# A change to a kernel

A Trainium2 kernel in raw Bass. Each change is traced through the code before it is run; then its result is given, and at the end why.

## The inputs

From the reference program:

~~~python
kernel_name = 'mk_flamingo_gated_d1_seqx_r4_33f162'
~~~

The reference program's inputs, by name, type and shape:

~~~text
x: float32 [4, 512, 512]
ctx_1024: float32 [4, 512, 256]
g_xattn: float32 [1]
g_ffn: float32 [1]
L0_xattn_in_proj_w: float32 [512, 256]
L0_xattn_conv_w: float32 [512, 4]
L0_xattn_conv_b: float32 [512]
L0_xattn_x_proj_w: float32 [48, 512]
L0_xattn_dt_proj_w: float32 [512, 16]
L0_xattn_dt_proj_b: float32 [512]
L0_xattn_A_log: float32 [512, 16]
L0_xattn_D: float32 [512]
L0_ffn_w1: float32 [2048, 512]
L0_ffn_g1: float32 [512]
L0_ffn_w2: float32 [2048, 512]
L0_ffn_g2: float32 [512]
L0_ffn_w3: float32 [512, 2048]
L0_ffn_g3: float32 [2048]
~~~

## The kernel

This version passes the check below. Parts that the changes do not touch are left out, as marked.

~~~python
from contextlib import ExitStack
import numpy as np
import concourse.bass as bass
from concourse import mybir
F32 = mybir.dt.float32
BF16 = mybir.dt.bfloat16
F16 = mybir.dt.float16
F8 = mybir.dt.float8e4
ALU = mybir.AluOpType
ACT = mybir.ActivationFunctionType
AX = mybir.AxisListType
P = 128
B, L, D = 4, 512, 512
DM, NS, DR, DC = 256, 16, 16, 4
H = 2048
ET = D // P
Q = 4
NH = NS // 4
KQ = B * ET
NT = B * L // P
LAG_F, LAG_G, LAG_O = ET, ET + 1, ET + 2
TAIL = KQ - LAG_F
EARLY = ET + 1
NB = 4
XB = 2
WB = 3
UB = ET + 2
AHEAD = ET + 1
WCH = 12
LEARLY = 5
LAST_FILL = 20
FILL = (4, 10, 4)
# ... lines 33 to 36 left out
ALPHA_AT = 12
TERN_AT = 7
ARTANH_HALF = 0.5493061443340549
# ... lines 40 to 47 stand in the diff
    jobs = [("winT", 0), ("winT", 1), ("xprojT", 0), ("dtwT", 0), ("ctxT", 0, 0), ("ctxT", 0, 1)]
    jobs += [("inproj", m) for m in range(ET)] + [("xproj", 0), ("dt", 0), ("dt", 1)]
    jobs += [("ctxT", 1, 0), ("ctxT", 1, 1), ("inproj", ET)]
    for k in range(KQ):
        b, et = divmod(k, ET)
        f, g = k - LAG_F, k - LAG_G
        for q in range(Q):
            s = Q * k + q
            if q == 0:
                if k + AHEAD < KQ:
                    jobs.append(("inproj", k + AHEAD))
                if et == ET - 1 and b + 1 < B:
                    jobs.append(("xproj", b + 1))
# ... lines 61 to 70 stand in the diff
                jobs += [("ctxT", b + 2, 0), ("ctxT", b + 2, 1)]
            if TERN_AT < s <= TERN_AT + WCH:
                jobs += [("wT", s - TERN_AT - 1, i) for i in range(4)]
            if q == 2 and f >= 0:
                jobs.append(("aT", f))
            if q == 3 and k == KQ - 1:
                jobs += gate_up(f, range(2)) + [("yzT", k)] + gate_up(f, [2, 3])
            elif q == 3 and f >= 0:
                jobs += gate_up(f, range(4))
# ... lines 80 to 82 left out
    for ft in range(TAIL, NT):
# ... lines 84 to 95 left out
def flamingo_block(nc, x, ctx_in, g_xattn, g_ffn, in_proj_w, conv_w, conv_b, x_proj_w, dt_proj_w, dt_proj_b,
                   A_log, D_skip, w1, g1, w2, g2, w3, g3, out):
    scratch = nc.dram_tensor("bc_scratch", [B, 2 * NS, L], F32).ap()
    with ExitStack() as ctx:
        def sb(name, shape, dt=F32):
            return ctx.enter_context(nc.sbuf_tensor(name, shape, dt))
        def psum(name, shape, dt=F32):
            return ctx.enter_context(nc.psum_tensor(name, shape, dt))
        def sem(name):
# ... lines 105 to 113 stand in the diff
        conv_col = sb("conv_col", [P, ET, DC])
        convb_col = sb("convb_col", [P, ET])
# ... lines 116 to 122 stand in the diff
        odd_inv = g1b[:, 0:24].rearrange("p (j m) -> p j m", m=3)
        g2b = sb("g2b", [P, D])
        g3b = sb("g3b", [P, H])
        w1T = sb("w1T", [P, ET, H], F8)
        w2T = sb("w2T", [P, ET, H], F8)
        w3T = sb("w3T", [P, H // P, D], F8)
# ... lines 129 to 132 left out
        alpha = sb("alpha", [P, 3])
        at_mask = sb("at_mask", [P, 3], mybir.dt.uint32)
        half_neg = sb("half_neg", [P, 1])
        minus_magic = sb("minus_magic", [P, 1])
        ctxT = sb("ctxT", [P, DM // P, L])
        u = sb("u", [P, UB, L])
        xdbl = sb("xdbl", [DR + 2 * NS, L])
        delta = sb("delta", [P, ND, L])
        dl_rep = sb("dl_rep", [P, 2, L])
        du = sb("du", [P, 2, L])
        bc_rep = sb("bc_rep", [P, 3, NH, L])
        dA = sb("dA", [P, 2, NH, L])
# ... lines 145 to 155 stand in the diff
        fsc = sb("fsc", [P, 4, 3])
        a12 = sb("a12", [P, 2, D])
        am = sb("am", [P, 2])
        aq = sb("aq", [P, 4, 2])
        deq = sb("deq", [P, 4, 2])
# ... lines 161 to 164 left out
        h_max = sb("h_max", [P, 2])
        h_pow = sb("h_pow", [P, 2])
        halves = sb("halves", [P, 2])
# ... lines 168 to 173 stand in the diff
        y_ps = psum("y_ps", [P, L])
        ld_ctx = sem("ld_ctx")
        ld_win = sem("ld_win")
        ld_wx = sem("ld_wx")
        dl_bc = sem("dl_bc")
        ld_small = sem("ld_small")
# ... lines 180 to 193 left out
        masks = sem("masks")
# ... lines 195 to 206 left out
        tap_diag = sem("tap_diag")
# ... lines 208 to 222 left out
        row_mean = sem("row_mean")
        row_square = sem("row_square")
# ... lines 225 to 229 left out
        fvar = sem("fvar")
        frstd = sem("frstd")
        fbias = sem("fbias")
        xn_done = sem("xn_done")
        a_mul = sem("a_mul")
        a_scale = sem("a_scale")
        a_quant = sem("a_quant")
        aT_done = sem("aT_done")
        silu_done = sem("silu_done")
        deq_done = sem("deq_done")
        up_done = sem("up_done")
# ... lines 241 to 246 left out
        alpha_done = sem("alpha_done")
# ... lines 248 to 263 left out
        def filled(eng, job):
            eng.wait_ge(full[RING[job] % NB], RING[job] // NB + 1)
# ... lines 266 to 293 left out
        def b_rep(b):
            return bc_rep[:, 2 * b % 3, :, :]
        def c_rep(b):
# ... lines 297 to 302 stand in the diff
            if b == B - 1:
                return g3b[:, :].rearrange("p (t d) -> p t d", d=D)
            words = (w1T, w2T, w3T)[b][:, :, :].rearrange("p a h -> p (a h)").bitcast(F32)
            return words.rearrange("p (t d) -> p t d", d=D)
        def hidden(ft):
            return h[:, :] if ft < TAIL else hb[:, ft - TAIL, :, :].rearrange("p a l -> p (a l)")
# ... lines 309 to 336 left out
        def _(sp):
# ... lines 338 to 342 left out
            sp.dma_start(hb[0:DR + 2 * NS, 1, 0, :], x_proj_w).then_inc(ld_wx, 16)
            sp.dma_start(hb[:, 2, 0, 0:ET * DR].rearrange("p (t r) -> p t r", r=DR),
                         dt_proj_w.rearrange("(t p) r -> p t r", p=P)).then_inc(ld_wx, 16)
            sp.dma_start(conv_col[:, :, :], conv_w.rearrange("(t p) c -> p t c", p=P)).then_inc(ld_small, 16)
            with nc.allow_non_contiguous_dma(reason="channel vectors as columns"):
                for col, vec in ((convb_col, conv_b), (dtb_col, dt_proj_b), (d_col, D_skip)):
                    sp.dma_start(col[:, :], vec.rearrange("(t p) -> p t", p=P)).then_inc(ld_small, 16)
# ... lines 350 to 390 left out
            def load_xt(k):
# ... lines 392 to 394 left out
                sp.dma_start(xt[:, k % 2, :], x[b, P * et:P * (et + 1), :]).then_inc(ld_xt[k % 2], 16)
# ... lines 396 to 411 left out
            for k in range(KQ):
                b, et = divmod(k, ET)
                for q in range(Q):
# ... lines 415 to 430 left out
                    if 13 <= s < 16:
                        g, dst = ((g1, g1b), (g2, g2b), (g3, g3b))[s - 13]
# ... lines 433 to 436 left out
                        sp.dma_start(dst[:, :], g.partition_broadcast(P)).then_inc(ld_g, 16)
# ... lines 438 to 459 left out
        def _(pool):
            g = nc.gpsimd
            n = [0]
            def link(ins):
                n[0] += 1
                ins.then_inc(pool_seq, 1)
                pool.wait_ge(pool_seq, n[0])
            link(g.memset(ident[:, :], 0.0))
            g.affine_select(out=ident[:, :], in_=ident[:, :], compare_op=ALU.not_equal, fill=1.0, base=0,
                            pattern=[[-1, P]], channel_multiplier=1).then_inc(masks, 1)
            link(g.memset(ident16[:, :], 0.0))
            g.affine_select(out=ident16[:, :], in_=ident16[:, :], compare_op=ALU.not_equal, fill=1.0, base=0,
                            pattern=[[-1, P]], channel_multiplier=1).then_inc(ident16_done, 1)
            link(g.memset(sel_q[:, :], 0.0))
            sel = sel_q[:, :].rearrange("p (a e) -> p a e", e=32)
            for q in range(Q):
                ins = g.affine_select(out=sel, in_=sel, compare_op=ALU.not_equal, fill=1.0, base=-32 * q,
                                      pattern=[[0, 4], [-1, 32]], channel_multiplier=1)
                if q < Q - 1:
                    link(ins)
# ... lines 480 to 489 stand in the diff
            link(g.memset(halves[:, 0:1], 0.5))
            link(g.memset(halves[:, 1:2], -0.5))
            g.memset(half_neg[:, :], -0.5).then_inc(masks, 1)
            g.memset(minus_magic[:, :], -MAGIC).then_inc(masks, 1)
            def mul_du(k):
# ... lines 495 to 498 left out
                g.tensor_tensor(du[:, k % 2, :], delta[:, k % ND, :], u[:, k % UB, :], ALU.mult).then_inc(du_done, 1)
            def mul_gains(ft):
                pool.wait_ge(xn_done, ft + 1)
# ... lines 502 to 508 left out
            def h_gain(ft, i):
                half = slice(H // 2 * i, H // 2 * (i + 1))
                if ft < TAIL:
                    pool.wait_ge(h_pool, 2 * ft + i + 1)
                else:
                    pool.wait_ge(h_tail, 4 * (ft - TAIL) + 2 * (i + 1))
                    filled(pool, ("hT", ft - 1, i))
                g.tensor_tensor(gained(ft)[:, half], hidden(ft)[:, half], g3b[:, half], ALU.mult).then_inc(h_mul, 1)
            def times_up(ft, i):
                half = slice(H // 2 * i, H // 2 * (i + 1))
                pool.wait_ge(silu_done, 4 * ft + 2 * (i + 1))
                pool.wait_ge(up_done, 4 * ft + 2 * (i + 1))
                g.tensor_tensor(h[:, half], h[:, half], up_sb[:, half], ALU.mult).then_inc(h_pool, 1)
            def hidden_rms(ft):
                pool.wait_ge(hss_done, 2 * (ft + 1))
                link(g.tensor_scalar(h_ss[:, 2:3], h_ss[:, 0:1], h_ss[:, 1:2], H * RMS_EPS, ALU.add, ALU.add))
                pool.wait_ge(h_scale, ft)
                g.tensor_tensor(h_pow[:, :], h_ss[:, 2:3].to_broadcast([P, 2]), halves[:, :], ALU.pow).then_inc(h_rstd, 1)
            def hidden_deq(ft):
                pool.wait_ge(h_scale, ft + 1)
                pool.wait_ge(o_done, ft)
                pool.wait_ge(h_rstd, ft + 1)
                if ft == 0:
                    pool.wait_ge(alpha_done, 1)
# ... lines 533 to 540 stand in the diff
                        pool.wait_ge(scan_done, 2 * s + half + 1)
                        if half:
                            pool.wait_ge(hc_half, s // Q - LAG_F + 1)
                        part = hb[:, s % 4, 2 * half:2 * half + 2, :]
                        g.tensor_tensor(part, part, c_rep(s // 16)[:, 2 * half:2 * half + 2, :], ALU.mult).then_inc(done, 1)
                    return
                pool.wait_ge(scan_done, 2 * (s + 1))
                if s % 16 == 0:
# ... lines 549 to 561 stand in the diff
                g.tensor_tensor(hb[:, s % 4, 0:2, :], hb[:, s % 4, 0:2, :], c_rep(B - 1)[:, 0:2, :], ALU.mult)\
                 .then_inc(hc_first, 1)
            def z_affine():
                pool.wait_ge(z_stats, KQ)
                link(g.tensor_scalar(z_bias[:, :], zmv[:, :, 0], -1.0, 0.0, ALU.mult, ALU.add))
                link(g.tensor_scalar(z_scale[:, :], zmv[:, :, 1], LN_EPS, 1.0, ALU.add, ALU.mult))
                link(g.tensor_tensor(z_scale[:, :], z_scale[:, :], half_neg[:, :].to_broadcast([P, KQ]), ALU.pow))
                g.tensor_tensor(z_bias[:, :], z_bias[:, :], z_scale[:, :], ALU.mult).then_inc(z_scaled, 1)
            def tern(c):
# ... lines 571 to 573 left out
                g.tensor_scalar(whole_chunk(c), whole_chunk(c), w_inv[:, c // 4:c // 4 + 1], MAGIC,
                                ALU.mult, ALU.add).then_inc(w_tern, 1)
            def alpha_small():
                pool.wait_ge(w_mean, 1)
                link(g.tensor_tensor(at[:, 4, :], wm[:, :], wm[:, :], ALU.mult))
                link(g.tensor_tensor(at[:, 1, :], at[:, 4, :], odd_inv[:, 7, :], ALU.mult))
                for j in range(6, -1, -1):
                    link(g.tensor_tensor(at[:, 1, :], at[:, 1, :], odd_inv[:, j, :], ALU.add))
# ... lines 582 to 587 stand in the diff
                for q in range(Q):
                    s = Q * k + q
                    if s >= 1:
                        times_c(s - 1)
                    if TERN_AT <= s < TERN_AT + WCH:
                        tern(s - TERN_AT)
                    if s == TERN_AT:
# ... lines 595 to 610 stand in the diff
                            row_rstd(f)
                        if f >= 0:
                            mul_gains(f)
                        if gt >= 0:
                            hidden_deq(gt)
            first_half_c()
            times_up(TAIL - 1, 0)
            h_gain(TAIL - 1, 0)
            row_rstd(TAIL)
# ... lines 620 to 637 left out
        def _(act):
# ... lines 639 to 643 left out
            def copy_out(job, dst, src, done):
                filled(act, job)
                a.activation(dst, src, ACT.Copy).then_inc(done, 1)
# ... lines 647 to 654 left out
            def tap(m):
                et = m % ET
                filled(act, ("inproj", m))
                if m == 0:
                    act.wait_ge(ld_small, 64)
                if m >= UB:
                    act.wait_ge(du_done, m - UB + 1)
                    act.wait_ge(skip_mm, m - UB + 1)
                if m > AHEAD:
                    a.activation(u[:, m % UB, :], bank(("inproj", m))[:, :], ACT.Copy).then_inc(tap_done, 1)
                    return
                a.activation(u[:, m % UB, :], bank(("inproj", m))[:, :], ACT.Identity, bias=convb_col[:, et:et + 1],
                             scale=conv_col[:, et, DC - 1:DC]).then_inc(tap_done, 1)
            def conv_evac(m):
                filled(act, ("conv", m))
                a.activation(u[:, m % UB, :], bank(("conv", m))[:, :], ACT.Identity, bias=convb_col[:, m % ET:m % ET + 1])\
                 .then_inc(conv_done, 1)
            def silu_u(m):
                act.wait_ge(conv_done, m + 1)
                a.activation(u[:, m % UB, :], u[:, m % UB, :], ACT.Silu).then_inc(u_done, 1)
            def row_stats(ft):
                n_sum = row_sums(ft)
                row = x1[:, (ft // ET) % XB, ft % ET, :]
                act.wait_ge(x1_done, ET * (ft // ET + 1))
                if ft >= ET:
# ... lines 680 to 688 stand in the diff
                act.wait_ge(ld_xt[k % 2], 16 * (k // 2 + 1))
                a.activation(xt[:, k % 2, :], xt[:, k % 2, :], ACT.Silu, bias=z_bias[:, k:k + 1],
                             scale=z_scale[:, k:k + 1]).then_inc(z_done, 1)
            def xproj_evac(b):
                job = ("xproj", b)
                filled(act, job)
                if b >= 1:
                    act.wait_ge(sc_out, 16 * b)
                a.activation(xdbl[:, :], bank(job)[0:DR + 2 * NS, :], ACT.Copy).then_inc(xdbl_done, 1)
            def step_sizes(first):
# ... lines 699 to 701 left out
                for k in (first, first + 1):
# ... lines 703 to 707 left out
                    if k - 2 - LAG_G >= 0:
                        act.wait_ge(hss_done, 2 * (k - 2 - LAG_G + 1))
                    filled(act, ("dt", k))
                    a.activation(delta[:, k % ND, :], bank(("dt", k))[:, :], ACT.Softplus,
                                 bias=dtb_col[:, k % ET:k % ET + 1]).then_inc(delta_done, 1)
                a.preload_act_table_set(EXP_LN)
            def exps(s, halves=range(2)):
# ... lines 715 to 719 left out
                if s == 0:
                    act.wait_ge(a_done, 2)
                    act.wait_ge(masks, 7)
                if s >= 2:
                    act.wait_ge(scan_done, 2 * (s - 1))
                for half in halves:
                    for i in (2 * half, 2 * half + 1):
                        ins = a.activation(dA[:, s % 2, i, 1:L], dl[:, 1:L], ACT.Exp,
                                           scale=a_neg[:, s % 16, i:i + 1])
                    ins.then_inc(exp_done, 1)
            def gate_silu(ft, c):
                job = ("gate", ft, c)
                filled(act, job)
                act.wait_ge(deq_done, 2 * (ft + 1))
                if ft >= TAIL and c == 0:
                    act.wait_ge(sum_done, 2 * KQ)
                a.activation(hidden(ft)[:, 512 * c:512 * c + 512], bank(job)[:, :], ACT.Silu,
                             scale=deq[:, ft % 4, 0:1]).then_inc(silu_done, 1)
            def scale_up(ft, c):
# ... lines 739 to 742 left out
                a.activation(up_sb[:, 512 * c:512 * c + 512], bank(job)[:, :], ACT.Copy,
                             scale=deq[:, ft % 4, 1:2]).then_inc(up_done, 1)
            def normalise(ft):
                act.wait_ge(fbias, ft + 1)
# ... lines 747 to 750 left out
                a.activation(rows_of(ft)[:, 1, :], x1[:, (ft // ET) % XB, ft % ET, :], ACT.Identity,
                             bias=fsc[:, ft % 4, 2:3], scale=fsc[:, ft % 4, 1:2]).then_inc(xn_done, 1)
            def quant(ft):
                act.wait_ge(a_scale, ft + 1)
                for i in range(2):
                    row = rows_of(ft)[:, i, :]
                    a.activation(row, row, ACT.Copy, bias=QMAGIC, scale=aq[:, ft % 4, i:i + 1]).then_inc(a_quant, 1)
# ... lines 758 to 768 left out
            def quant_hidden(ft, halves=range(2)):
                act.wait_ge(h_scale, ft + 1)
                for i in halves:
                    half = gained(ft)[:, H // 2 * i:H // 2 * (i + 1)]
                    a.activation(half, half, ACT.Copy, bias=QMAGIC, scale=h_sc[:, 2:3]).then_inc(h_quant, 1)
            def evac_aT(ft):
# ... lines 775 to 777 left out
                a.activation(rows_T(ft).rearrange("p m a b -> p (m a b)"), bank16(("aT", ft)), ACT.Copy,
                             bias=-OFFSET16).then_inc(aT_done, 1)
            def square_sum(ft, i):
# ... lines 781 to 790 left out
                a.activation(delta[:, unused % ND, :].bitcast(BF16), hidden(ft)[:, H // 2 * i:H // 2 * (i + 1)], ACT.Square,
                             accum_out=h_ss[:, i:i + 1]).then_inc(hss_done, 1)
# ... lines 793 to 798 left out
            for k in range(KQ):
                b, et = divmod(k, ET)
                f, g = k - LAG_F, k - LAG_G
                for q in range(Q):
# ... lines 803 to 812 left out
                    if q == 0 and g >= 0:
# ... lines 814 to 819 left out
                        if et == ET - 1 and b + 1 < B:
# ... lines 821 to 823 left out
                    if q == 0 and g < 0:
                        tap(k + AHEAD)
                        if et == ET - 1 and b + 1 < B:
                            xproj_evac(b + 1)
# ... lines 828 to 841 stand in the diff
                        ctx_evac(b + 2)
                    if TERN_AT < s <= TERN_AT + WCH:
                        c = s - TERN_AT - 1
                        if c == 0:
                            act.wait_ge(z_read, KQ)
                        for i in range(4):
                            filled(act, ("wT", c, i))
                            a.activation(wT_dst(c, i), wT_src(c, i), ACT.Sign, bias=minus_magic[:, :], saturate=False)\
                             .then_inc(wT_done, 1)
                        j = c + WCH + WB
                        if j < 2 * WCH:
                            a.dma_start(chunk_buf(j), chunk_src(j % WCH)).then_inc(chunk_ld(j)[0], 16)
                    if q == 3:
# ... lines 855 to 862 stand in the diff
                                    normalise(TAIL)
                                gate_silu(f, c)
                                scale_up(f, c)
                        if k + 1 < KQ:
                            a.preload_act_table_set(EXP_LN)
                    for c in abs_chunks(s):
                        act.wait_ge(*chunk_ld(c))
                        a.activation(chunk_buf(c), chunk_buf(c), ACT.Abs, accum_out=wsum[:, c:c + 1])\
# ... lines 871 to 900 left out
        def _(dve):
            v = nc.vector
            n = [0]
            def mark(ins):
                n[0] += 1
                ins.then_inc(dve_seq, 1)
                return n[0]
            def after(count):
                dve.wait_ge(dve_seq, count)
            def link(ins):
                after(mark(ins))
            def conv_tap(m, shift):
                et = m % ET
                dve.wait_ge(tap_done, m + 1)
                filled(dve, ("inproj", m))
                dst = u[:, m % UB, shift:L]
# ... lines 917 to 919 left out
            def z_row_stats(b):
                dve.wait_ge(ld_z[b], 16)
                for t in range(ET):
                    v.bn_stats(zst[:, ET * b + t, :], z_rows(b)[:, t, :]).then_inc(z_read, 1)
                dve.wait_ge(z_read, ET * (b + 1))
                for k in range(ET * b, ET * (b + 1)):
                    v.bn_aggr(zmv[:, k, :], zst[:, k, :]).then_inc(z_stats, 1)
            dve.wait_ge(masks, 1)
            dve.wait_ge(ld_small, 64)
            for et in range(ET):
                v.tensor_scalar(diag_d[:, et, :], ident[:, :], d_col[:, et:et + 1], None, ALU.mult).then_inc(diag_done, 1)
# ... lines 931 to 933 left out
            for et in range(ET):
                for shift in (1, 2):
                    link(conv_tap(et, shift))
                conv_tap(et, 3).then_inc(conv_done, 1)
# ... lines 938 to 953 left out
            def scan(s, half):
# ... lines 955 to 958 left out
                v.tensor_tensor_scan(hb[:, s % 4, 2 * half:2 * half + 2, :].rearrange("p a l -> p (a l)"),
                                     dA[:, s % 2, 2 * half:2 * half + 2, :].rearrange("p a l -> p (a l)"),
                                     dbu_ps[:, :, :].rearrange("p a l -> p (a l)"), 0.0,
                                     ALU.mult, ALU.add).then_inc(scan_done, 1)
            def evac_magic(job, dst, signal):
                filled(dve, job)
                v.tensor_scalar(dst, bank16(job), -OFFSET16, None, ALU.add).then_inc(signal, 1)
            def mul_up(ft, c):
                job = ("up", ft, c)
                filled(dve, job)
                dve.wait_ge(silu_done, 4 * ft + c + 1)
                dst = hidden(ft)[:, 512 * c:512 * c + 512]
                v.scalar_tensor_tensor(dst, bank(job)[:, :], deq[:, ft % 4, 1:2], dst, ALU.mult, ALU.mult).then_inc(h_tail, 1)
            def add_scan(k):
                bb, e2 = divmod(k, ET)
                job = ("yzT", k)
                filled(dve, job)
                if k == 0:
                    dve.wait_ge(gate_done, 1)
                if e2 == 0:
                    dve.wait_ge(ld_x1[bb % XB], 16 if bb < XB else 16 * (1 + ET))
                dst = x1[:, bb % XB, :, P * e2:P * (e2 + 1)]
                v.scalar_tensor_tensor(dst, bank(job)[:, :].rearrange("p (t e) -> p t e", e=P),
                                       gates[:, 0:1], dst, ALU.mult, ALU.add).then_inc(x1_done, 1)
# ... lines 983 to 985 left out
                return v.bn_stats(fst[:, :], x1[:, (ft // ET) % XB, ft % ET, :])
            def row_aggr(ft):
                return v.bn_aggr(fmv[:, ft % 4, :], fst[:, :])
# ... lines 989 to 1008 stand in the diff
                if ft >= 4:
                    dve.wait_ge(a_quant, 2 * (ft - 3))
                v.reciprocal(aq[:, ft % 4, :], am[:, :]).then_inc(a_scale, 1)
            def dequant_scales(ft):
                if ft >= 4:
                    dve.wait_ge(silu_done, 4 * (ft - 3))
                    dve.wait_ge(up_done, 4 * (ft - 3))
                for i in range(2):
                    v.tensor_scalar(deq[:, ft % 4, i:i + 1], am[:, i:i + 1], alpha[:, i:i + 1], None, ALU.mult)\
                     .then_inc(deq_done, 1)
            def tail_gains():
                dve.wait_ge(xn_done, TAIL + 1)
# ... lines 1021 to 1023 left out
            def last_times_c():
# ... lines 1025 to 1027 left out
                v.tensor_tensor(hb[:, s % 4, 2:4, :], hb[:, s % 4, 2:4, :], c_rep(B - 1)[:, 2:4, :], ALU.mult).then_inc(hc_last, 1)
            def weight_scales():
# ... lines 1030 to 1033 left out
                v.tensor_scalar(wm[:, :], bank(("wsum", 0))[:, 0:3], 1.0 / (H * D), None, ALU.mult).then_inc(w_mean, 1)
# ... lines 1035 to 1040 left out
                v.scalar_tensor_tensor(at[:, 5, :], wm[:, :], 1.0, at[:, 3, :], ALU.add, ALU.mult).then_inc(w_scale, 1)
            def alpha_large():
# ... lines 1043 to 1048 left out
                v.tensor_scalar(alpha[:, 2:3], alpha[:, 2:3], gates[:, 1:2], float(np.sqrt(H)), ALU.mult, ALU.mult)\
                 .then_inc(alpha_done, 1)
            def gated_y(k):
# ... lines 1052 to 1055 left out
                v.tensor_tensor(yz[:, :], y_ps[:, :], xt[:, k % 2, :], ALU.mult).then_inc(yz_done, 1)
            def output(ft):
# ... lines 1058 to 1061 left out
                dst = x1[:, b % XB, t, :]
                v.scalar_tensor_tensor(dst, bank(job)[:, :], h_deq[:, :], dst, ALU.mult, ALU.add).then_inc(o_done, 1)
            def hidden_max(ft, i):
                if ft == NT - 1 and i == 1:
                    dve.wait_ge(h_gain_last, 1)
                else:
                    dve.wait_ge(h_mul, 2 * ft + i + 1)
                return mark(v.tensor_reduce(h_max[:, i:i + 1], gained(ft)[:, H // 2 * i:H // 2 * (i + 1)], AX.X, ALU.max,
                                            apply_absolute_value=True))
# ... lines 1071 to 1075 left out
            def quant_last():
                half = gained(NT - 1)[:, H // 2:H]
                dve.wait_ge(h_scale, NT)
                v.tensor_scalar(half, half, h_sc[:, 2:3], QMAGIC, ALU.mult, ALU.add).then_inc(h_last, 1)
            def hidden_scales(ft):
                dve.wait_ge(h_rstd, ft + 1)
                link(v.tensor_scalar(h_sc[:, 0:1], h_pow[:, 0:1], float(1e-4 / np.sqrt(H)), h_max[:, 0:1], ALU.mult, ALU.max))
                link(v.tensor_scalar(h_sc[:, 1:2], h_sc[:, 0:1], h_max[:, 1:2], 1.0 / 127.0, ALU.max, ALU.mult))
                v.reciprocal(h_sc[:, 2:3], h_sc[:, 1:2]).then_inc(h_scale, 1)
            def evac_hT(ft):
                evac_magic(("hT", ft, 0), hT[:, 0:8, :].rearrange("p a b -> p (a b)"), hT_dve)
            def convolve(m):
                link(conv_tap(m, 1))
                link(conv_tap(m, 2))
                conv_tap(m, 3).then_inc(conv_done, 1)
            for k in range(KQ):
                b, et = divmod(k, ET)
                f, g = k - LAG_F, k - LAG_G
                for q in range(Q):
                    s = Q * k + q
                    add_input(s, 0)
# ... lines 1097 to 1118 stand in the diff
                    if s == TERN_AT - 1:
                        weight_scales()
                    if s == ALPHA_AT:
# ... lines 1122 to 1131 stand in the diff
                            link(row_aggr(f))
                            row_var(f)
                        if k == 0:
# ... lines 1135 to 1143 stand in the diff
                row_var(ft)
            def hidden_row_scales(ft):
                if ft == TAIL - 1:
                    hidden_max(ft, 0)
                after(hidden_max(ft, 1))
                hidden_scales(ft)
            last_times_c()
            gated_y(KQ - 1)
            add_scan(KQ - 1)
# ... lines 1153 to 1183 left out
        def _(pe):
            mm, tr = nc.tensor.matmul, nc.tensor.transpose
# ... lines 1186 to 1190 left out
            def transpose4(job, src, rows=P, cols=P, step=P):
                dst, done = take(job)
                for t in range(4):
                    ins = tr(dst[0:cols, step * t:step * t + rows], src(t), ident[0:rows, 0:rows])
                ins.then_inc(done, 1)
            pe.wait_ge(masks, 1)
# ... lines 1197 to 1207 left out
            def in_proj(m):
                b, et = divmod(m, ET)
# ... lines 1210 to 1212 left out
                dst, done = take(("inproj", m))
                for i in range(2):
                    ins = mm(dst[:, :], w_inT[:, i, P * et:P * (et + 1)], ctxT[:, i, :], start=(i == 0), stop=(i == 1))
                ins.then_inc(done, 1)
            def x_proj(b):
                dst, done = take(("xproj", b))
                pe.wait_ge(win_done, 3)
                for et in range(ET):
                    m = ET * b + et
                    pe.wait_ge(u_done, m + 1)
                    ins = mm(dst[0:DR + 2 * NS, :], w_xT[:, et, :], u[:, m % UB, :], start=(et == 0), stop=(et == ET - 1))
# ... lines 1224 to 1233 stand in the diff
                et = k % ET
                dst, done = take(("dt", k))
                pe.wait_ge(win_done, 4)
                pe.wait_ge(xdbl_done, k // ET + 1)
                mm(dst[:, :], w_dtT[:, P * et:P * (et + 1)], xdbl[0:DR, :], start=True, stop=True).then_inc(done, 1)
            def bcast_du(s):
                k, q = divmod(s, Q)
                pe.wait_ge(du_done, k + 1)
                if s == 0:
                    pe.wait_ge(masks, 2)
# ... lines 1244 to 1246 left out
                mm(du_ps[:, :], sel_q[rows, :], du[rows, k % 2, :], start=True, stop=True).then_inc(du_bc, 1)
            def sum_states(p):
# ... lines 1249 to 1251 left out
                    pe.wait_ge(hc_done, 2 * p + 2)
                for n in range(2 * NH):
                    i, s = n // 2, 2 * p + n % 2
# ... lines 1255 to 1261 stand in the diff
                if k == 0:
                    pe.wait_ge(diag_done, ET)
                    pe.wait_ge(exp_done, 2)
# ... lines 1265 to 1267 left out
                mm(y_ps[:, :], diag_d[:, k % ET, :], u[:, k % UB, :], start=True, stop=False).then_inc(skip_mm, 1)
            def gate_up(ft, c, s_next=None):
# ... lines 1270 to 1272 left out
                for m, (name, w) in enumerate((("gate", w1T), ("up", w2T))):
                    dst, done = take((name, ft, c))
                    for t in range(ET):
                        ins = mm(dst[:, :], rows_T(ft)[:, m, t, :], w[:, t, 512 * c:512 * (c + 1)],
                                 start=(t == 0), stop=(t == ET - 1))
                    ins.then_inc(done, 1)
# ... lines 1279 to 1294 left out
            pe.wait_ge(masks, 7)
            pe.wait_ge(delta_done, 1)
            mm(y_ps[:, :], sel_q[0:32, :], delta[0:32, 0, :], start=True, stop=True).then_inc(dl_bc, 1)
            bcast_du(0)
            ctx_transpose(1)
# ... lines 1300 to 1313 stand in the diff
                                 low_half(gained(ft)[:, P * (8 * j + t):P * (8 * j + t + 1)]), ident16[:, :])
                    ins.then_inc(full[RING["hT", ft, j] % NB], 1)
            def keep_clock(job, ft, count):
                dst, done = take(job)
                for t in range(count):
                    mm(dst[:, :], rows_T(ft)[:, t % 2, t // 2 % ET, :], w1T[:, t % ET, 0:512], start=True, stop=True)
                return dst, done
            def transpose_yz(k):
                f = k + 1 - LAG_F
                if f >= 1 and k + 1 < KQ and not sizes_due(k + 1):
                    dst, done = keep_clock(("yzT", k), f - 1, FILL[0])
                else:
                    dst, done = take(("yzT", k))
                pe.wait_ge(yz_done, k + 1)
                for t in range(4):
                    ins = tr(dst[:, P * t:P * (t + 1)], yz[:, P * t:P * (t + 1)], ident[:, :])
                ins.then_inc(done, 1)
            def transpose_rows(ft):
                take(("aT", ft))
                for i in range(2):
                    pe.wait_ge(a_quant, 2 * ft + i + 1)
                    for t in range(4):
                        ins = tr(bank16(("aT", ft))[:, P * (4 * i + t):P * (4 * i + t + 1)],
                                 low_half(rows_of(ft)[:, i, P * t:P * (t + 1)]), ident16[:, :])
                ins.then_inc(full[RING["aT", ft] % NB], 1)
            def down(ft, s_next=None):
                if ft < KQ - LAG_G:
                    dst, done = keep_clock(("down", ft), ft, FILL[2])
                else:
                    dst, done = take(("down", ft))
# ... lines 1344 to 1346 left out
                for t in range(H // P):
# ... lines 1348 to 1351 left out
                    ins = mm(dst[:, :], hT[:, t, :], w3T[:, t, :], start=(t == 0), stop=(t == H // P - 1))
                ins.then_inc(done, 1)
            for k in range(KQ):
                b, et = divmod(k, ET)
                f, g = k - LAG_F, k - LAG_G
                for q in range(Q):
                    s = Q * k + q
                    if q == 0:
                        if k < EARLY:
                            in_proj(k + AHEAD)
                        bcast_du(s + 1)
                        if EARLY <= k < KQ - AHEAD:
                            in_proj(k + AHEAD)
                        if et == ET - 1 and b + 1 < B:
                            x_proj(b + 1)
                        if k >= 1:
                            sum_states(2 * k - 1)
                    if q == 1:
# ... lines 1370 to 1383 stand in the diff
                            down(g, s + 1)
                        else:
                            bcast_du(s + 1)
# ... lines 1387 to 1389 left out
                    if q == 3 and et == 2 and b + 2 < B:
# ... lines 1391 to 1404 left out
                    if s == TERN_AT - 1:
                        dst, done = take(("wsum", 0))
                        pe.wait_ge(w_tot, 1)
                        mm(dst[:, 0:3], ones[:, :], at[:, 7, :], start=True, stop=True).then_inc(done, 1)
# ... lines 1409 to 1423 left out
def kernel(**inputs):
# ... lines 1425 to 1430 left out
    for name in _INS:
        a = _np.ascontiguousarray(inputs[name])
        arrays[f"in_{name}_dram"] = a
        args.append(nc.dram_tensor(f"in_{name}_dram", a.shape, _mybir.dt.from_np(a.dtype), kind="ExternalInput").ap())
    for i, (shape, dtype) in enumerate(_OUTS):
        dt = _mybir.dt.from_np(_np.dtype(dtype))
        args.append(nc.dram_tensor(f"out_{i}_dram", shape, dt, kind="ExternalOutput").ap())
# ... lines 1438 to 1441 left out
~~~

## The check

Each version is built for the chip and then run in the instruction-level simulator with its race detector on. The run must end, and the outputs must be finite and agree with the reference within bounds. A version can fail by a data race, a semaphore race, a deadlock, NaN or inf, wrong values, a read of memory that it has not written, or a refusal by the build. The simulator fills memory that was never written with NaN and refuses most reads of bytes that still belong to an earlier tile. The race detector takes semaphore waits and drains, with what follows from them, as order. Queue order serves between TensorE's matmuls and transposes, except in the row-tile case below; on another engine it does not order a compute instruction's write after an earlier compute instruction's read, whatever the distance. It also counts as data races, when nothing orders them, two engines on one PSUM bank and 32-partition quadrant, reads included; two matmuls from different row tiles of one tiling mode into one bank and quadrant; and two Pool instructions in which different Q7 cores both read or both write the same 16 partitions, the cores being counted from each operand's start partition. A wait on an engine's compute instruction covers its earlier compute instructions. Most reads of SBUF or PSUM bytes last written under another tensor's name are refused, padding included.

## Change 1, to the kernel above

~~~diff
--- before.py
+++ after.py
@@ -40,8 +40,19 @@
 LN_EPS, RMS_EPS = 1e-5, 1e-8
 def sizes_due(k):
     return k % 2 == 1 and k + 2 < KQ
-def conv_first(k):
-    return k >= LEARLY and k % ET != ET - 1
+def early_convs(k):
+    if k < LEARLY or k % ET == ET - 1:
+        return []
+    m = k + AHEAD - (k % ET == 0)
+    return [m] if m < KQ else []
+def late_convs(k):
+    if k < 1 or k % ET == ET - 1:
+        return []
+    if k % ET == 0:
+        m = [k + AHEAD] if k >= LEARLY else [k + AHEAD - 1, k + AHEAD]
+    else:
+        m = [k + AHEAD] if k < LEARLY else []
+    return [i for i in m if i < KQ]
 def ring_order():
     def gate_up(ft, chunks):
         return [(m, ft, c) for c in chunks for m in ("gate", "up")]
@@ -61,10 +72,10 @@
             if q == 1:
                 if sizes_due(k):
                     jobs += [("dt", k + 1), ("dt", k + 2)]
-                pair = [("yzT", k - 1)] if k >= 1 else []
-                if k >= 1 and k + AHEAD < KQ:
-                    pair.insert(0 if conv_first(k) else len(pair), ("conv", k + AHEAD))
-                jobs += pair
+                jobs += [("conv", m) for m in early_convs(k)]
+                if k >= 1:
+                    jobs.append(("yzT", k - 1))
+                jobs += [("conv", m) for m in late_convs(k)]
             if q == 2 and g >= 0:
                 jobs += [("hT", g, 0), ("hT", g, 1), ("down", g)]
             if q == 3 and et == 2 and b + 2 < B:
@@ -105,9 +116,7 @@
             return ctx.enter_context(nc.semaphore(name))
         ident = sb("ident", [P, P])
         ident16 = sb("ident16", [P, P], F16)
-        ones = sb("ones", [P, P])
         sel_q = sb("sel_q", [P, P])
-        sel_s = sb("sel_s", [P, 32])
         w_inT = sb("w_inT", [P, DM // P, D])
         w_xT = sb("w_xT", [P, ET, DR + 2 * NS])
         w_dtT = sb("w_dtT", [DR, D])
@@ -116,7 +125,7 @@
         dtb_col = sb("dtb_col", [P, ET])
         d_col = sb("d_col", [P, ET])
         diag_d = sb("diag_d", [P, ET, P])
-        diag_w = sb("diag_w", [P, DC, P])
+        diag_w = sb("diag_w", [P, ET, DC, P])
         a_neg = sb("a_neg", [P, ET * Q, NH])
         gates = sb("gates", [P, 2])
         g1b = sb("g1b", [P, D])
@@ -145,11 +154,9 @@
         hb = sb("hb", [P, 4, NH, L])
         yz = sb("yz", [P, L])
         xt = sb("xt", [P, 2, L])
-        zst = sb("zst", [P, KQ, 6])
-        zmv = sb("zmv", [P, KQ, 2])
         z_scale = sb("z_scale", [P, KQ])
         z_bias = sb("z_bias", [P, KQ])
-        z_junk = sb("z_junk", [P, D], BF16)
+        z_junk = sb("z_junk", [P, D], F8)
         x1 = sb("x1", [P, XB, ET, D])
         fst = sb("fst", [P, 6])
         fmv = sb("fmv", [P, 4, 2])
@@ -168,6 +175,10 @@
         h_sc = sb("h_sc", [P, 3])
         h_deq = sb("h_deq", [P, 1])
         hT = sb("hT", [P, H // P, P], BF16)
+        early_words = hT[:, :, :].rearrange("p a b -> p (a b)").bitcast(F32)
+        ones = early_words[:, 0:P]
+        zst = early_words[:, P:P + 6 * KQ].rearrange("p (k m) -> p k m", m=6)
+        zmv = early_words[:, 2 * P:2 * P + 2 * KQ].rearrange("p (k m) -> p k m", m=2)
         ring = [psum(f"ring{j}", [P, 512]) for j in range(NB)]
         dbu_ps = psum("dbu_ps", [P, 2, L])
         du_ps = psum("du_ps", [P, L])
@@ -297,6 +308,8 @@
             return bc_rep[:, (2 * b + 1) % 3, :, :]
         def by_act(ft):
             return ft < TAIL and ft % ET
+        def vector_rows(ft):
+            return ft // ET + 1 if ft < TAIL else TAIL // ET + ft - TAIL + 1
         def row_sums(ft):
             return ft - ft // ET
         def z_rows(b):
@@ -480,10 +493,6 @@
             ins.then_inc(masks, 1)
             for j in range(2):
                 g.memset(dA[:, j, :, 0:1], 0.0).then_inc(masks, 1)
-            link(g.memset(sel_s[:, :], 0.0))
-            for lo in range(4):
-                link(g.affine_select(out=sel_s[:, :], in_=sel_s[:, :], compare_op=ALU.not_equal, fill=1.0,
-                                     base=-32 * lo, pattern=[[-1, 32]], channel_multiplier=1))
             for j in range(8):
                 link(g.memset(odd_inv[:, j, :], 1.0 / (2 * j + 3)))
             g.memset(ones[:, :], 1.0).then_inc(masks, 1)
@@ -533,8 +542,25 @@
                 g.tensor_scalar(h_deq[:, :], h_sc[:, 1:2], h_pow[:, 1:2], alpha[:, 2:3], ALU.mult, ALU.mult)\
                  .then_inc(h_deq_done, 1)
             def row_rstd(ft):
-                pool.wait_ge(fvar, ft + 1)
+                pool.wait_ge(fvar, vector_rows(ft))
                 g.tensor_tensor(fsc[:, ft % 4, 1:2], fsc[:, ft % 4, 0:1], half_neg[:, :], ALU.pow).then_inc(frstd, 1)
+            def row_affine(ft):
+                if ft >= 4:
+                    pool.wait_ge(xn_done, ft - 3)
+                pool.wait_ge(row_square, row_sums(ft))
+                col = fsc[:, ft % 4, :]
+                link(g.tensor_scalar(col[:, 0:1], fmv[:, ft % 4, 1:2], (1.0 + RMS_EPS) / D, RMS_EPS * LN_EPS,
+                                     ALU.mult, ALU.add))
+                link(g.tensor_tensor(col[:, 1:2], col[:, 0:1], half_neg[:, :], ALU.pow))
+                g.tensor_tensor(col[:, 2:3], fmv[:, ft % 4, 0:1], col[:, 1:2], ALU.mult).then_inc(fbias, 1)
+            def dequant_scales(ft):
+                pool.wait_ge(a_scale, ft + 1)
+                if ft == 0:
+                    pool.wait_ge(alpha_done, 1)
+                if ft >= 4:
+                    pool.wait_ge(silu_done, 4 * (ft - 3))
+                    pool.wait_ge(up_done, 4 * (ft - 3))
+                g.tensor_tensor(deq[:, ft % 4, :], am[:, :], alpha[:, 0:2], ALU.mult).then_inc(deq_done, 2)
             def times_c(s):
                 if s % Q == 3 and s // Q >= LAG_F:
                     for half, done in ((0, hc_half), (1, hc_done)):
@@ -549,13 +575,9 @@
                     pool.wait_ge(ld_c, 64 * (s // 16 + 1))
                 g.tensor_tensor(hb[:, s % 4, :, :], hb[:, s % 4, :, :], c_rep(s // 16), ALU.mult)\
                  .then_inc(hc_done, 1)
-            def diag_taps(m):
-                if m == AHEAD + 1:
-                    pool.wait_ge(ld_small, 64)
-                else:
-                    filled(pool, ("conv", m - 1))
-                g.tensor_tensor(diag_w[:, :, :], ident[:, :].unsqueeze(1).to_broadcast([P, DC, P]),
-                                conv_col[:, m % ET, :].unsqueeze(2).to_broadcast([P, DC, P]), ALU.mult).then_inc(tap_diag, 1)
+            def diag_taps(et):
+                g.tensor_tensor(diag_w[:, et, :, :], ident[:, :].unsqueeze(1).to_broadcast([P, DC, P]),
+                                conv_col[:, et, :].unsqueeze(2).to_broadcast([P, DC, P]), ALU.mult).then_inc(tap_diag, 1)
             def first_half_c():
                 s = Q * KQ - 1
                 pool.wait_ge(scan_done, 2 * s + 1)
@@ -582,6 +604,10 @@
                     link(g.tensor_tensor(at[:, 1, :], at[:, 1, :], at[:, 4, :], ALU.mult))
                 link(g.tensor_tensor(at[:, 1, :], at[:, 1, :], ones[:, 0:3], ALU.add))
                 g.tensor_tensor(alpha[:, :], at[:, 1, :], wm[:, :], ALU.mult).then_inc(at_series, 1)
+            pool.wait_ge(masks, 1)
+            pool.wait_ge(ld_small, 64)
+            for et in range(ET):
+                diag_taps(et)
             z_affine()
             for k in range(KQ):
                 f, gt = k - LAG_F, k - LAG_G
@@ -595,16 +621,15 @@
                         alpha_small()
                     if q == 0 and gt >= 0:
                         times_up(gt, 0)
+                        h_gain(gt, 0)
                         times_up(gt, 1)
                         if f % ET:
-                            row_rstd(f)
-                        h_gain(gt, 0)
+                            row_affine(f)
                         h_gain(gt, 1)
-                    if q == 2 and k + 1 + AHEAD < KQ:
-                        diag_taps(k + 1 + AHEAD)
+                        hidden_rms(gt)
+                    if q == 2 and f >= 0:
+                        dequant_scales(f)
                     if q == 1:
-                        if gt >= 0:
-                            hidden_rms(gt)
                         if k + 1 < KQ:
                             mul_du(k + 1)
                         if f >= 0 and f % ET == 0:
@@ -680,9 +705,9 @@
                     act.wait_ge(fbias, ft - ET + 1)
                 if n_sum > 1:
                     act.wait_ge(row_square, n_sum - 1)
-                a.activation(z_junk[:, :], row, ACT.Copy, scale=-1.0 / D, accum_out=fmv[:, ft % 4, 0:1]).then_inc(row_mean, 1)
+                a.activation(z_junk[:, :], row, ACT.Copy, scale=-1.0 / D, accum_out=fmv[:, ft % 4, 0:1], saturate=False).then_inc(row_mean, 1)
                 act.wait_ge(row_mean, n_sum)
-                a.activation(z_junk[:, :], row, ACT.Square, bias=fmv[:, ft % 4, 0:1], accum_out=fmv[:, ft % 4, 1:2])\
+                a.activation(z_junk[:, :], row, ACT.Square, bias=fmv[:, ft % 4, 0:1], accum_out=fmv[:, ft % 4, 1:2], saturate=False)\
                  .then_inc(row_square, 1)
             def silu_z(k):
                 act.wait_ge(z_scaled, 1)
@@ -828,14 +853,14 @@
                     if q == 1:
                         if sizes_due(k):
                             step_sizes(k + 1)
-                        if k + AHEAD < KQ and conv_first(k):
-                            conv_evac(k + AHEAD)
+                        for m in early_convs(k):
+                            conv_evac(m)
                         if f >= 0 and f % ET:
                             normalise(f)
                         if g >= 0:
                             quant_hidden(g)
-                        if 1 <= k < KQ - AHEAD and not conv_first(k):
-                            conv_evac(k + AHEAD)
+                        for m in late_convs(k):
+                            conv_evac(m)
                     if q == 2 and f >= 0:
                         quant(f)
                     if q == 3 and et == 2 and b + 2 < B:
@@ -855,8 +880,8 @@
                         silu_z(k)
                         if k == 0:
                             silu_u(ET)
-                        if k + AHEAD < KQ:
-                            silu_u(k + AHEAD)
+                        for m in early_convs(k) + late_convs(k):
+                            silu_u(m)
                         if f >= 0:
                             for c in range(4):
                                 if k == KQ - 1 and c == 3:
@@ -989,20 +1014,19 @@
             def row_var(ft):
                 if ft >= 4:
                     dve.wait_ge(xn_done, ft - 3)
-                if by_act(ft):
-                    dve.wait_ge(row_square, row_sums(ft))
-                v.tensor_scalar(fsc[:, ft % 4, 0:1], fmv[:, ft % 4, 1:2],
-                                (1.0 + RMS_EPS) / D if by_act(ft) else 1.0 + RMS_EPS, RMS_EPS * LN_EPS,
+                v.tensor_scalar(fsc[:, ft % 4, 0:1], fmv[:, ft % 4, 1:2], 1.0 + RMS_EPS, RMS_EPS * LN_EPS,
                                 ALU.mult, ALU.add).then_inc(fvar, 1)
             def row_bias(ft):
-                dve.wait_ge(frstd, ft + 1)
-                v.tensor_scalar(fsc[:, ft % 4, 2:3], fmv[:, ft % 4, 0:1], fsc[:, ft % 4, 1:2],
-                                1.0 if by_act(ft) else -1.0, ALU.mult, ALU.mult).then_inc(fbias, 1)
+                dve.wait_ge(frstd, vector_rows(ft))
+                v.tensor_scalar(fsc[:, ft % 4, 2:3], fmv[:, ft % 4, 0:1], fsc[:, ft % 4, 1:2], -1.0, ALU.mult, ALU.mult)\
+                 .then_inc(fbias, 1)
             def quant_scales(ft):
                 if ft == TAIL:
                     dve.wait_ge(a_tail, 2)
                 else:
                     dve.wait_ge(a_mul, 2 * (ft if ft < TAIL else ft - 1) + 2)
+                if 1 <= ft <= TAIL:
+                    dve.wait_ge(deq_done, 2 * ft)
                 link(v.tensor_reduce(am[:, :], rows_of(ft), AX.X, ALU.max, apply_absolute_value=True))
                 v.tensor_scalar(am[:, 0:1], am[:, 0:1], 1e-4, 1.0 / 127.0, ALU.max, ALU.mult)
                 link(v.tensor_scalar(am[:, 1:2], am[:, 1:2], 1e-4, 1.0 / 127.0, ALU.max, ALU.mult))
@@ -1097,22 +1121,24 @@
                     if q == 1:
                         if k == 0:
                             convolve(AHEAD)
+                        if g >= 0:
+                            hidden_max(g, 0)
                     if q == 2:
                         if f >= 0 and f % ET == 0:
                             row_bias(f)
+                        if k >= 1 and et:
+                            add_scan(k - 1)
                     scan(s, 0)
                     add_input(s, 1)
                     if q == 3 and g >= 0:
                         output(g)
                     if q == 1 and g >= 0:
-                        hidden_max(g, 0)
                         top = hidden_max(g, 1)
-                    if q == 0 and f >= 0 and f % ET:
-                        row_var(f)
-                    if q == 1 and f >= 0 and f % ET:
-                        row_bias(f)
                     if q == 1 and k >= 1:
                         gated_y(k - 1)
+                    if q == 1 and g >= 0:
+                        after(top)
+                        hidden_scales(g)
                     if q == 2:
                         if f >= 0:
                             quant_scales(f)
@@ -1122,10 +1148,7 @@
                         alpha_large()
                     scan(s, 1)
                     if q == 1:
-                        if g >= 0:
-                            after(top)
-                            hidden_scales(g)
-                        if k >= 1:
+                        if k >= 1 and et == 0:
                             add_scan(k - 1)
                         if f >= 0 and f % ET == 0:
                             link(row_stats(f))
@@ -1135,9 +1158,6 @@
                             for shift in (1, 2):
                                 link(conv_tap(ET, shift))
                             conv_tap(ET, 3).then_inc(conv_done, 1)
-                    if q == 2:
-                        if f >= 0:
-                            dequant_scales(f)
             def rows(ft):
                 link(row_stats(ft))
                 link(row_aggr(ft))
@@ -1224,10 +1244,10 @@
                 ins.then_inc(done, 1)
             def convolve(m):
                 pe.wait_ge(tap_done, m + 1)
-                pe.wait_ge(tap_diag, m - AHEAD)
+                pe.wait_ge(tap_diag, ET)
                 dst, done = take(("conv", m))
                 for shift in range(DC):
-                    ins = mm(dst[:, shift:L], diag_w[:, DC - 1 - shift, :], u[:, m % UB, 0:L - shift],
+                    ins = mm(dst[:, shift:L], diag_w[:, m % ET, DC - 1 - shift, :], u[:, m % UB, 0:L - shift],
                              start=(shift == 0), stop=(shift == DC - 1))
                 ins.then_inc(done, 1)
             def dt_proj(k):
@@ -1255,7 +1275,7 @@
                     if s == Q * KQ - 1 and i % 2 == 0:
                         pe.wait_ge(hc_last if i else hc_first, 1)
                     q = s % Q
-                    ins = mm(y_ps[32 * q:32 * q + 32, :], sel_s[:, :], hb[:, s % 4, i, :],
+                    ins = mm(y_ps[32 * q:32 * q + 32, :], sel_q[:, 0:32], hb[:, s % 4, i, :],
                              start=False, stop=(i == NH - 1))
                 ins.then_inc(sum_done, 1)
             def skip_term(k):
@@ -1300,14 +1320,16 @@
             in_proj(ET)
             pe.wait_ge(ident16_done, 1)
             def transpose_hidden(ft):
-                if ft < KQ - LAG_G or ft == NT - 1:
+                k = ft + LAG_G
+                spare = k < KQ and k % ET != ET - 1 and not late_convs(k)
+                if spare or ft == NT - 1:
                     keep_clock(("hT", ft, 0), ft, FILL[1] if ft < NT - 1 else LAST_FILL)
                 for j in range(2):
                     if ft == NT - 1 and j == 1:
                         pe.wait_ge(h_last, 1)
                     else:
                         pe.wait_ge(h_quant, 2 * ft + j + 1)
-                    if j or KQ - LAG_G <= ft < NT - 1:
+                    if j or not (spare or ft == NT - 1):
                         take(("hT", ft, j))
                     for t in range(8):
                         ins = tr(bank16(("hT", ft, j))[:, P * t:P * (t + 1)],
@@ -1370,14 +1392,14 @@
                         if sizes_due(k):
                             for t in range(2):
                                 dt_proj(k + 1 + t)
-                        if k < KQ - AHEAD and conv_first(k):
-                            convolve(k + AHEAD)
+                        for m in early_convs(k):
+                            convolve(m)
                         if k >= 1:
                             transpose_yz(k - 1)
                         bcast_du(s + 1)
                         skip_term(k)
-                        if 1 <= k < KQ - AHEAD and not conv_first(k):
-                            convolve(k + AHEAD)
+                        for m in late_convs(k):
+                            convolve(m)
                     if q == 2:
                         if g >= 0:
                             transpose_hidden(g)
~~~

### Trace

1. Hunks in order.
 - `conv_first` is replaced by the lists `early_convs` and `late_convs`; `ring_order` places the `("conv", m)` jobs from them around `yzT`.
 - `ones` and `sel_s` are dropped as tensors; `diag_w` becomes [P, ET, DC, P]; `zst` and `zmv` are dropped; `z_junk` becomes F8.
 - `ones`, `zst` and `zmv` become views of `hT`.
 - `vector_rows` is added; `row_rstd` and `row_bias` count by it.
 - Pool: `sel_s` building is removed, `row_affine` and `dequant_scales` are added, `diag_taps(et)` runs once per et before `z_affine`, and gains and rms are reordered.
 - ACT: `saturate=False` on the row statistics; `conv_evac` and `silu_u` run over the new lists.
 - DVE: row work for ACT rows is removed, `deq_done` is awaited in `quant_scales`, and `hidden_max`, `hidden_scales` and `add_scan` move.
 - PE: `tap_diag` wait of ET, `diag_w[:, m % ET, ...]`, `sel_q[:, 0:32]`, the `spare` rule, and convolutions over the lists.

2. Convolution lists, with ET = 4, AHEAD = 5, LEARLY = 5, KQ = 16. k=0 gives [] and []. k=1 gives late [6]; k=2 late [7]; k=3 nothing; k=4 late [8, 9]; k=5 early [10]; k=6 early [11]; k=7 nothing; k=8 early [12], late [13]; k=9 [14]; k=10 [15]; k=11 nothing; from k=12 on m is at least 16 and is filtered. So PE convolutions cover 6..15 once each, in order, and the ring, PE and ACT read the same lists. For the PE path that is complete.

3. `silu_u` used the old line `if k + AHEAD < KQ: silu_u(k + AHEAD)`, which starts at k=0 with m=5. Does the new loop `for m in early_convs(k) + late_convs(k): silu_u(m)` keep m=5? At k=0 `early_convs` returns [] because 0 < LEARLY, and `late_convs` returns [] because of `if k < 1`. Channel tile 5 is convolved on DVE instead, by `if k == 0: convolve(AHEAD)`, so it is in neither list. The line above covers only `silu_u(ET)`, that is m=4. The unprinted ACT lines are unchanged, and the passing version already got m=5 from the deleted line; a second SiLU there would have applied it twice. So `silu_u(5)` has gone.

4. Consequence of step 3 on `u_done`. Each `silu_u` adds 1, and tiles 0..3 give 4 before the loop's contribution. ACT's increments: tile 4 at k=0 gives 5; tile 6 at k=1 gives 6; tile 7 at k=2 gives 7; nothing at k=3; tiles 8 and 9 at k=4 give 8 and 9.
 PE at k=3, q=0 has et = 3 and b + 1 = 1, so it runs `x_proj(1)`, whose loop does `pe.wait_ge(u_done, m + 1)` for m = 4, 5, 6, 7: values 5, 6, 7, 8. The last needs 8, while ACT reaches only 7 by the end of k=2.

5. Can ACT get to k=4 and supply the eighth? At k=3, q=0, g = 3 - 5 < 0, so ACT runs `tap(8)` and then `xproj_evac(1)`, which begins with `filled(act, job)` for `("xproj", 1)`. That bank is filled only by `ins.then_inc(done, 1)` after the last matmul of `x_proj(1)`. ACT waits for PE and PE waits for ACT's `silu_u(8)`, one k later on ACT's queue. No other printed line increments `u_done`. The cycle closes whatever the timing. Before it, the waits for 6 and 7 would also have passed with tile 5 still without SiLU, but the hang comes before any result.

6. Does anything stop earlier? `hT` views: `hT` holds 2048 bf16 = 1024 fp32 words; `ones` takes 0..127, `zst` 128..223, `zmv` 256..287, all in the half `hT[:, 0:8, :]`. Pool's reads of `zmv` and `ones` precede `at_series`, and the first `hT` write is at k=5, beyond the hang. The writes go under `hT`'s own name.

7. `sel_q[:, 0:32]`: the selects with base -32q and pattern [[0, 4], [-1, 32]] set 1 where p - 32q = e, so columns 0..31 hold p mod 32 = e, which is what `sel_s` held. `masks` loses no increment, since the `sel_s` instructions used only `link`.

8. `diag_taps`: Pool waits `masks` 1 and `ld_small` 64, writes four slabs, and `tap_diag` reaches 4 = ET, which PE awaits. Every slab is written before its read, and nothing in that Pool prefix depends on PE.

9. SBUF: `diag_w` grows by 6144 bytes; `ones` 512, `sel_s` 128, `zst` 384, `zmv` 128 and `z_junk` 512 return 1664, a net 4480. Several tensors are in left-out lines, so no total can be formed. The Trainium skill's SBUF page gives about 208 KiB usable; nothing printed shows an overflow.

10. `z_junk` in F8: the Trainium skill's activation tables page says the accumulator output adds fp32 results, so the statistics do not pass through F8. `row_stats` starts at f ≥ 0, which is k ≥ 4, after the hang. `row_affine`, `dequant_scales` and `vector_rows` first run there too.

11. Weighing: the missing `silu_u(5)` leaves `u_done` one short at k=3, a certain mutual wait between PE and ACT on every schedule, before the row and quantisation changes, or `evac_hT`'s writes over the `hT` views, are exercised. A space refusal is possible but unsupported. The forecast is a deadlock in `x_proj(1)`.

Verdict before the run: it deadlocks (chance of passing: 3 in 100).

### Result

The version deadlocked.

~~~text
DeadlockException: Deadlock detected!
simulate(): machine quiescent with 40 timeline(s) still parked — deadlock:
  Core 0: PE waits for ACT, ACT waits for PE.
  Core 0: PE is stuck at I-4823 (Matmult, kernel.py:1243): u_done (Sem137) is 7 and must be >= 8. ACT I-1787 (Activation, kernel.py:699) would add 1, but comes 99 instructions after I-1635, where ACT is stuck; 7 more instructions would add to it.
  Core 0: ACT is stuck at I-1
~~~

## Trying a fix

Steps 3 to 5 found this fault: with tile 5 in neither list at k=0, `silu_u(5)` is lost, so `u_done` stays at 7 while PE in `x_proj(1)` needs 8, and ACT cannot reach `silu_u(8)`. The message is cut at ACT's stuck instruction. The repair restores that call beside `silu_u(ET)`, which leaves the PE lists alone.

~~~diff
--- before.py
+++ after.py
@@ -881,4 +881,5 @@
                         if k == 0:
                             silu_u(ET)
+                            silu_u(AHEAD)
                         for m in early_convs(k) + late_convs(k):
                             silu_u(m)
~~~

At k=0 ACT now applies SiLU to tiles 4 and 5, whose convolutions DVE has signalled, so `u_done` reaches 8 at k=2 and `x_proj(1)` passes. Tiles 6 to 15 still come once each from the lists, giving 16 in all. The patch adds no memory. What remains is the row, quantisation and `hT` code from k=4 on, which the deadlock hid; its printed counts agree, but left-out lines leave some risk. Chance of passing: 72 in 100.

The patched version passed the check.

The pass confirms that the hang is gone and that nothing it hid fails the check; the patched version was not run on a chip. The patch cures the fault: it restores a missing activation and its increment, adds no other order, and keeps both lists and the rest of the change. The count of 16 takes tiles 0 to 3 from left-out lines. No hunk is proven alone, and no printed place shows the same slip.

## Why change 1 failed

A wait for at least a count passes only when enough increments can come without depending, directly or through another engine, on what the waiting engine does after that wait. The rule comes from the code's semaphore counts; the same waits would hang a chip (not run). Before the change the deleted line covered tile 5, which DVE convolves, because its test was `k + AHEAD < KQ` and not membership in PE's lists.

The trace in hindsight. The forecast of the trace was right, and steps 3 to 5 decided it. Step 3 leans partly on inference about left-out ACT lines; the stall, and the pass once the call was restored, bear it out.

Step 9 left the space total open; the version was built and simulated, so space did not refuse it. Step 10 and the `hT` writes of step 6 concern code after the hang, while the places of steps 7 and 8 are in use before it. The patched version keeps all those lines and passes, which supports these four steps together, though no run tested one of them alone.

To carry over. When a loop over `k + AHEAD` is replaced by lists built for one engine's work, enumerate which indices the old loop covered, including those whose work another engine did, and recount the semaphore against each of its waits.
